# A change to a kernel

A Trainium2 kernel in raw Bass. Each change is traced through the code before it is run; then its result is given, and at the end why.

## The inputs

From the reference program:

~~~python
kernel_name = 'mk_gnn_resnorm_d4_gnn_r32_c984d5'
~~~

The reference program's inputs, by name, type and shape:

~~~text
x: float32 [3125, 32]
src: int32 [100000]
dst: int32 [100000]
edge_type_86: int32 [100000]
L0_gnn_weight: float32 [16, 32, 32]
L0_gnn_w_comp: float32 [86, 16]
L0_gnn_self_loop_weight: float32 [32, 32]
L0_gnn_A1_w: float32 [32, 32]
L0_gnn_A1_b: float32 [32]
L0_gnn_A2_w: float32 [32, 32]
L0_gnn_A2_b: float32 [32]
L0_gnn_rel_emb: float32 [86, 32]
L2_gnn_attn_w: float32 [64]
~~~

## The kernel

This version passes the check below. Parts that the changes do not touch are left out, as marked.

~~~python
from contextlib import ExitStack
from math import sqrt
import concourse.bass as bass
from concourse import mybir
F32, I32 = mybir.dt.float32, mybir.dt.int32
BF16, F16, FP8, U8 = mybir.dt.bfloat16, mybir.dt.float16, mybir.dt.float8e4, mybir.dt.uint8
ALU, ACT, AX = mybir.AluOpType, mybir.ActivationFunctionType, mybir.AxisListType
P = 128
NODES, FEAT = 3125, 32
BLOCKS = -(-NODES // P)
NODES_PAD = BLOCKS * P
EDGES = 100000
TILES = -(-EDGES // P)
RELS, BASES = 86, 16
ROW = 64
BANK = 512
CHUNKS = [(c, min(BANK, NODES - c)) for c in range(0, NODES, BANK)]
PER_BANK = BANK // ROW
STEPS, ALPHA = 10, 0.1
SLOPE, EPS = 0.01, 1e-5
FAR = 1e30
REL_ROW = FEAT + FEAT * FEAT
EDGE_COLS = 4
EDGES_PAD = TILES * P
SLOTS = 4
GROUPS = -(-TILES // SLOTS)
WINDOW = SLOTS * P
GROUPED = GROUPS * WINDOW
PAGE = 20
STARTS = (0, 1, 5, 9)
WIDTH = 11
HOTS = WIDTH + 1
PAIR_DSTS = (8, WIDTH, WIDTH, HOTS)
PAIRS = PAGE * BLOCKS
LINE = 7
LINES = GROUPS // LINE
BATCH = 4
BATCHES = GROUPS // BATCH
AHEAD = 21
SIDES = 14
PAGES = 8
DELAY = BATCH + 2
LINE_ROWS = 98
LINE_GROUPS = GROUPS // LINE_ROWS
NOWHERE = NODES_PAD - 1
ROWS_BY_SCALAR = 1
MIXES = BASES + 1
SCORED = FEAT + 1
REL_COLS = SCORED + BASES
SIDE = RELS + PAGE
PROJ = 2 * FEAT + SCORED
PROJ_AT, PROJ_PER_BANK = 100, 5
assert LINES * LINE == GROUPS == BATCHES * BATCH and PAIRS <= BANK and LINE_ROWS * LINE_GROUPS == GROUPS
ADJ_COLS = BLOCKS * P
ADJ_MAX = 16
PARTS = 2 * FEAT + 1
PART_SCALE = 128.0
SET = 4
SETS = -(-BLOCKS // SET)
SUM_AT = 72
SOFT = FEAT + 1
SOFT_SCALE = 8192.0
SOFT_PER_BANK = 7
MASKS = 4
SRC_NORM_MAX, DST_NORM_MAX = 0.945, 100.0
SUM_BANKS = 8 - SET
EARLY = 5 * SET
P_REL, P_SUM, P_MAX, P_SOFT, P_OUTDEG, P_PROP = range(6)
ROWS_GATHERED = {P_REL: 3, P_SUM: 1, P_MAX: 2, P_SOFT: 2, P_OUTDEG: 0, P_PROP: 1}
SUM_COLS = {P_REL: FEAT, P_SUM: FEAT + 1, P_SOFT: FEAT + 1, P_OUTDEG: 1, P_PROP: FEAT}
def rows_of(b):
    return min(P, NODES - b * P)
class Chain:
    def __init__(self, eng, sem):
        self.eng, self.sem, self.count, self.loops = eng, sem, 0, []
    def value(self):
        total = self.count
        for var, per_turn, _, _ in self.loops:
            total = var * per_turn + total
        return total
    def link(self, instruction):
        self.step(instruction)
        self.wait()
    def step(self, instruction):
        instruction.then_inc(self.sem, 1)
        self.count += 1
    def wait(self):
        self.eng.wait_ge(self.sem, self.value())
    def enter(self, var, turns, per_turn):
        self.loops.append((var, per_turn, turns, self.count))
    def leave(self):
        _, per_turn, turns, start = self.loops.pop()
        assert self.count - start == per_turn, (self.count - start, per_turn)
        self.count = start + turns * per_turn
class Carver:
    def __init__(self, whole, words):
        self.whole, self.words, self.at = whole, words, 0
    def cut(self, cols, dt=F32, n=P, n0=0):
        size = {F32: 4, I32: 4, BF16: 2, F16: 2, FP8: 1}[dt]
        words = -(-cols * size // 4)
        ap = self.whole[n0:n0 + n, self.at:self.at + words]
        self.at += words
        assert self.at <= self.words, (self.at, self.words)
        return (ap if dt == F32 else ap.bitcast(dt))[:, 0:cols]
def gnn(nc, x_pad, edges, src_cols, dst_cols, next_cols, bases, dst_rows_in, rel_rows_in, a1_rows, a2_rows, rel_emb_cols,
         weight, w_comp, w_comp_t, self_loop, a1_t, a2_t, rel_emb, attn_w, out):
    ctx = ExitStack()
    with ctx:
        def sb(name, shape, dt=F32):
            return ctx.enter_context(nc.sbuf_tensor(name, shape, dt))
        def sem(name):
            return ctx.enter_context(nc.semaphore(name))
        feat_table = nc.dram_tensor("feat_table", [NODES_PAD, ROW], F32, kind="Internal").ap()
        dst_table = nc.dram_tensor("dst_table", [NODES_PAD, FEAT], F32, kind="Internal").ap()
        dst_parts = nc.dram_tensor("dst_parts", [NODES_PAD, 3 * REL_COLS], BF16, kind="Internal").ap()
        line_table = nc.dram_tensor("line_table", [2, GROUPED], BF16, kind="Internal").ap()
        rel_table = nc.dram_tensor("rel_table", [RELS, REL_ROW], F32, kind="Internal").ap()
        x = sb("x", [P, BLOCKS, FEAT])
        rows = sb("rows", [P, BLOCKS, ROW])
        dst_rows = sb("dst_rows", [P, BLOCKS, FEAT])
        agg = sb("agg", [P, BLOCKS, FEAT + 1])
        work = sb("work", [P, BLOCKS, FEAT])
# ... lines 123 to 125 left out
        aggT = sb("aggT", [FEAT + 1, NODES_PAD])
# ... lines 127 to 134 left out
        mix = sb("mix", [P, MIXES, FEAT])
        rel_side = sb("rel_side", [RELS, REL_COLS])
        ident = sb("ident", [P, P])
# ... lines 138 to 145 left out
        ADJ_WORDS = -(-BLOCKS * ADJ_COLS // 4)
# ... lines 147 to 161 left out
        ARENA = 21650
        arena = sb("arena", [P, ARENA])
        stay = Carver(arena, ARENA)
        src_t = stay.cut(GROUPS * SLOTS, I32)
        base_t = stay.cut(GROUPS + 1, I32)
# ... lines 167 to 186 left out
        sweep = Carver(arena, ARENA)
        sweep.at = stay.at
# ... lines 189 to 195 left out
        mixed = sweep.cut(2 * SLOTS * HOTS * MIXES).rearrange("p (h k d m) -> p h k d m", h=2, k=SLOTS, d=HOTS)
        sumsT = sweep.cut(2 * BATCH * PAGE * MIXES).rearrange("p (h d m) -> p h d m", h=2, m=MIXES)
        squares = sweep.cut(PAIRS, BF16)
        page_fp8 = sweep.cut(PAGES * PAIRS, FP8)
        pages = page_fp8.rearrange("p (u b d) -> p u b d", u=PAGES, d=PAGE)
        page_bytes = page_fp8.bitcast(U8).rearrange("p (u b d) -> p u b d", u=PAGES, d=PAGE)
        agg_pages = sweep.cut(2 * BATCH * PAGE, n=FEAT).rearrange("p (h c) -> p h c", h=2)
        nothing = sweep.cut(BANK, BF16, n=1)
        square_sums = sweep.cut(GROUPS)
        COUNTS, FETCHED, MIXED, MOVED, SMALL = [bank * BANK for bank in (0, 2, 4, 6, 7)]
        dense = Carver(arena, ARENA)
        parts = dense.cut(2 * BLOCKS * (PARTS + 1), F16).rearrange("p (s b c) -> p s b c", s=2, b=BLOCKS)
        restart = dense.cut(BLOCKS * FEAT).rearrange("p (b f) -> p b f", b=BLOCKS)
# ... lines 209 to 222 left out
        def soft_at(j):
            return (4 + j // SOFT_PER_BANK) * BANK + j % SOFT_PER_BANK * 2 * SOFT
        ps = ctx.enter_context(nc.psum_tensor("ps", [P, 8 * BANK], F32))
        def ps_block(b, cols, n=P, first_bank=0):
            at = first_bank * BANK + b * ROW
            return ps[0:n, at:at + cols]
        def ps_blocks(cols, b0, b1, n=P):
            return ps[0:n, b0 * ROW:b1 * ROW].rearrange("p (b c) -> p b c", c=ROW)[:, :, 0:cols]
        def proj_at(b):
            return b // PROJ_PER_BANK * BANK + b % PROJ_PER_BANK * PROJ_AT
        def proj_blocks(n, first, last):
            banks = ps[:, n * BANK:n * BANK + PROJ_PER_BANK * PROJ_AT].rearrange("p (b c) -> p b c", c=PROJ_AT)
            return banks[:, :, first:last]
        def sum_at(n, k):
            return k * BANK if n == 0 else (SET + (n - 1) % SUM_BANKS) * BANK + k * SUM_AT
# ... lines 238 to 256 left out
        row_distances, row_hot_ready = sem("row_distances"), sem("row_hot_ready")
        pairs_ready, pairs_used = sem("pairs_ready"), sem("pairs_used")
        squared, counts_copied = sem("squared"), sem("counts_copied")
        score_ready, weight_ready = sem("score_ready"), sem("weight_ready")
        mixed_ready, mixed_used, sumsT_copied = sem("mixed_ready"), sem("mixed_used"), sem("sumsT_copied")
        moved_out, moved_copied, pages_moved = sem("moved_out"), sem("moved_copied"), sem("pages_moved")
        sweep_cleared = sem("sweep_cleared")
        sweep_steps = sem("sweep_steps")
        flags_counted, flags_summed = sem("flags_counted"), sem("flags_summed")
        dense_steps = sem("dense_steps")
        layer_sums, layer_nodes, layer_copied = sem("layer_sums"), sem("layer_nodes"), sem("layer_copied")
        d_root_in, d_root_out = sem("d_root_in"), sem("d_root_out")
        parts_ready, set_summed, set_read = sem("parts_ready"), sem("set_summed"), sem("set_read")
# ... lines 270 to 295 left out
        LOADS = 19
        EDGE_LOADS = 5
        CONSTANTS = 6
# ... lines 299 to 301 left out
        TABLES = {P_REL: 2, P_SUM: 3, P_MAX: 5, P_SOFT: 6, P_OUTDEG: 6, P_PROP: 7}
        def either(eng, if_sorted, if_counted, otherwise):
            eng.wait_ge(flag_ready, 1)
            with eng.If(eng.value_load(flags[0:1, 0:1], min_val=0, max_val=1) == 0):
                if_sorted()
            eng.wait_ge(flag_ready, 2)
            with eng.If(eng.value_load(flags[0:1, 1:2], min_val=0, max_val=1) == 0):
                if_counted()
            with eng.Else():
                otherwise()
        block = ctx.enter_context(nc.Block())
        @block.sync
        def _(sp):
# ... lines 315 to 333 left out
            sp.dma_start(dst_parts.rearrange("(b p) (j c) -> p b j c", p=P, j=3), q_parts).then_inc(parts_stored, 16)
            sp.wait_ge(rows_made, 1)
            sp.dma_start(feat_table.rearrange("(b p) c -> p b c", p=P), rows[:]).then_inc(rows_stored, 16)
            def run_sweep():
                sp.wait_ge(lines_stored, 16)
                sp.wait_ge(parts_stored, 16)
                for g in range(GROUPS):
                    if g % LINE == 0:
                        c = g // LINE
                        if c >= 2:
                            sp.wait_ge(fetched, (c - 1) * LINE)
                        of = slice(c * LINE * WINDOW, (c + 1) * LINE * WINDOW)
                        sp.dma_start(lines[0:RELS, c % 2, :], line_table[0:1, of].to_broadcast([RELS, LINE * WINDOW]))\
                          .then_inc(line_in[c % 2], 16)
                        sp.dma_start(lines[RELS:SIDE, c % 2, :], line_table[1:2, of].to_broadcast([PAGE, LINE * WINDOW]))\
                          .then_inc(line_in[c % 2], 16)
                    if g >= SIDES:
                        sp.wait_ge(fetched, g - SIDES + 1)
                    base = sp.value_load(base_t[0:1, g:g + 1], min_val=0, max_val=NODES_PAD - PAGE)
                    sp.dma_start(side[RELS:SIDE, g % SIDES].rearrange("d j c -> d (j c)"),
                                 dst_parts[bass.ds(base, PAGE), :]).then_inc(side_in[g % SIDES], 16)
            def run_dense():
                sp.wait_ge(result_ready, 1)
                sp.dma_start(out.rearrange("(b p) f -> p b f", p=P), x[:]).then_inc(stored, 16)
                sp.wait_ge(stored, 16)
            def run_general():
                sp.dma_start(rel_rows[:, 0:FEAT], rel_emb).then_inc(embedding_in, 16)
                table = feat_table.rearrange("(b p) c -> p b c", p=P)
                dtable = dst_table.rearrange("(b p) c -> p b c", p=P)
                def load_tiles(base):
                    with sp.Fori(0, TILES) as t:
                        sp.wait_ge(tile_done, t + (base + 1))
                        sp.dma_start(edge[:], edges[bass.ds(t * P, P), :]).then_inc(edge_in, 16)
                for p in range(P_PROP):
                    sp.wait_ge(table_ready[p], 1)
# ... lines 369 to 384 left out
        def _(pool):
            def numbers(to, pattern, base, step):
                pool.iota(to, pattern=pattern, base=base, channel_multiplier=step,
                          allow_small_or_imprecise_dtypes=True).then_inc(constants_made, 1)
            numbers(pair_no[:], [[1, HOTS * BLOCKS]], 0, 0)
            numbers(row_no[:], [[1, P]], 0, 0)
            numbers(hot_no[:], [[1, HOTS]], 0, 0)
            numbers(side_no[:, 0:1], [[1, 1]], 0, 1)
            pool.memset(ident[:], 0.0).then_inc(constants_made, 1)
            pool.wait_ge(constants_made, CONSTANTS - 1)
            pool.affine_select(out=ident[:], in_=ident[:], compare_op=ALU.not_equal, fill=1.0, base=0,
                               pattern=[[-1, P]], channel_multiplier=1).then_inc(constants_made, 1)
            def gather(to, table, index, done):
                pool.indirect_dma_start(to, None, table, bass.IndirectOffsetOnAxis(ap=index, axis=0)).then_inc(done, 16)
            def hold():
                pool.sem_inc(turns, 1)
            def gather_group(g):
                for t in range(g * SLOTS, min((g + 1) * SLOTS, TILES)):
                    gather(xp[:, g % AHEAD, t % SLOTS, 0:FEAT], x_pad, src_t[:, t:t + 1], gathered[g % AHEAD])
# ... lines 404 to 406 left out
            def run_sweep():
                for g in range(AHEAD, GROUPS):
                    pool.wait_ge(mixed_used, g - AHEAD + 1)
                    gather_group(g)
            def run_dense():
                pool.wait_ge(range_in, 1)
                pool.partition_all_reduce(spread_of[:, 1:2], spread_of[:, 0:1], P, bass.bass_isa.ReduceOp.max)\
                    .then_inc(range_out, 1)
            def run_general():
                pool.wait_ge(rows_stored, 16)
                pool.iota(node_no, pattern=[[1, NODES]], base=0, channel_multiplier=0,
                          allow_small_or_imprecise_dtypes=True).then_inc(general_made, 1)
                pool.iota(edge_no, pattern=[[1, 1]], base=1 - P, channel_multiplier=1,
                          allow_small_or_imprecise_dtypes=True).then_inc(general_made, 1)
                def gather_tiles(p, tile, step=None):
                    with pool.Fori(0, TILES) as t:
                        pool.wait_ge(edge_in, (t + tile) * 16 + 16)
                        hold()
                        gather(src_row[:], feat_table, edge[:, 0:1], rows_in[p])
                        if ROWS_GATHERED[p] >= 2:
                            gather(dst_row[:], dst_table, edge[:, 1:2], rows_in[p])
                        if ROWS_GATHERED[p] >= 3:
                            gather(rel_row[:], rel_table, edge[:, 2:3], rows_in[p])
# ... lines 430 to 450 left out
        def _(pe):
# ... lines 452 to 472 left out
            def run_sweep():
                pe.wait_ge(sweep_cleared, 1)
                def fetch(g):
                    c = g // LINE
                    pe.wait_ge(lines_ready, c + 1)
                    pe.wait_ge(side_in[g % SIDES], 16 * (g // SIDES + 1))
                    if g >= 2:
                        pe.wait_ge(mixed_ready, g - 1)
# ... lines 481 to 487 left out
                def clear(at, cols):
                    nc.tensor.matmul(ps[:, at:at + cols], nothing[:, 0:P], nothing[:, 0:cols], start=True, stop=False)
# ... lines 490 to 520 left out
                                              mixed[:, h, q, WIDTH, :], start=False, stop=False, tile_position=(0, q * FEAT))
                    mm.then_inc(mixed_used, 1)
                def times_bases(c):
                    pe.wait_ge(sumsT_copied, (c + 1) * BATCH)
                    pe.wait_ge(moved_copied, c)
                    for m in range(MIXES):
                        mm = nc.tensor.matmul(ps[0:FEAT, MOVED:MOVED + BATCH * PAGE], mix[:, m, :], sumsT[:, c % 2, :, m],
                                              start=(m == 0), stop=(m == MIXES - 1))
                    mm.then_inc(moved_out, 1)
                clear(COUNTS, PAIRS)
                clear(MIXED, PAGE * MIXES)
                fetch(0)
                count(0)
# ... lines 534 to 539 left out
                        times_bases(g // BATCH - 1)
                times_bases(BATCHES - 1)
                pe.wait_ge(flags_counted, 1)
                nc.tensor.matmul(ps[:, SMALL:SMALL + 1], ones[:], flag_parts[:, 0:1], start=True, stop=True)\
                  .then_inc(flags_summed, 1)
            def run_dense():
                def to_nodes(cols, nth):
                    for b in range(BLOCKS):
                        if b % 4 == 0:
                            pe.wait_ge(layer_copied, (nth - 1) * len(CHUNKS) + b // 4 + 1)
                        mm = nc.tensor.matmul(ps_block(b, cols, rows_of(b)), aggT[0:cols, b * P:b * P + rows_of(b)],
                                              ident[0:cols, 0:cols], start=True, stop=True)
                    mm.then_inc(layer_nodes, 1)
                def neighbour_sum(before, half, cols):
                    for n in range(SETS):
                        blocks = range(n * SET, min((n + 1) * SET, BLOCKS))
                        if n > SUM_BANKS:
                            pe.wait_ge(set_read, before + (n - SUM_BANKS + 1))
                        spans = [(0, EARLY), (EARLY, BLOCKS)] if n == 0 else [(0, BLOCKS)]
                        for first, last in spans:
                            for j in blocks:
                                at = sum_at(n, j % SET)
                                for b in range(first, last):
                                    if n == 0 and j == 0 and b % SET == 0:
                                        pe.wait_ge(parts_ready, before + (b // SET + 1))
                                    mm = nc.tensor.matmul(ps[:, at:at + cols], adj[:, b, j * P:(j + 1) * P],
                                                          parts[:, half, b, 0:cols],
                                                          start=(b == 0), stop=(b == BLOCKS - 1))
                        mm.then_inc(set_summed, 1)
                to_nodes(FEAT, 1)
                neighbour_sum(0, 1, PARTS)
                pe.wait_ge(s_dst_ready, 1)
                for b in range(BLOCKS):
                    mm = nc.tensor.matmul(ps[:, b * P:(b + 1) * P], s_dst[:, b:b + 1].to_broadcast([P, P]), ident[:],
                                          start=True, stop=True)
                    if b % 4 == 3 or b == BLOCKS - 1:
                        mm.then_inc(score_row_out, 1)
                pe.wait_ge(score_row_copied, len(CHUNKS))
                for at in range(0, BLOCKS, SOFT_PER_BANK):
                    nc.tensor.matmul(ps[:, soft_at(at):soft_at(at) + SOFT_PER_BANK * 2 * SOFT], zero_row[0:1, 0:P],
                                     zero_row[0:1, :], start=True, stop=False)
                pe.wait_ge(soft_parts_ready, 2)
                for b in range(BLOCKS):
                    for j in range(BLOCKS):
                        for h in range(2):
                            nc.tensor.matmul(ps[0:rows_of(j), soft_at(j) + SOFT:soft_at(j) + 2 * SOFT],
                                             adj[:, b, j * P:j * P + rows_of(j)], minus_small[:, b, h, :],
                                             start=False, stop=False)
                    pe.wait_ge(above_ready, b + 1)
                    for j in range(BLOCKS):
                        for h in range(2):
                            mm = nc.tensor.matmul(ps[0:rows_of(j), soft_at(j):soft_at(j) + 2 * SOFT],
                                                  above[:, b % MASKS, j * P:j * P + rows_of(j)],
                                                  soft_parts[:, b, h].rearrange("p e c -> p (e c)"), start=False, stop=False)
                    mm.then_inc(above_used, 1)
                for at in range(0, BLOCKS, SOFT_PER_BANK):
                    mm = nc.tensor.matmul(ps[:, soft_at(at):soft_at(at) + SOFT_PER_BANK * 2 * SOFT], zero_row[0:1, 0:P],
                                          zero_row[0:1, :], start=False, stop=True)
                mm.then_inc(soft_summed, 1)
                for s in range(STEPS):
                    neighbour_sum((s + 1) * SETS, s % 2, 2 * FEAT)
            def run_general():
# ... lines 602 to 606 left out
                def edge_sums(p, tile):
# ... lines 608 to 618 left out
                    mm.then_inc(sums_out, 1)
                def to_nodes(p, nth):
                    pe.wait_ge(sums_copied, nth)
                    cols = SUM_COLS[p]
                    for b in range(BLOCKS):
                        mm = nc.tensor.matmul(ps_block(b, cols, rows_of(b)), aggT[0:cols, b * P:b * P + rows_of(b)],
                                              ident[0:cols, 0:cols], start=True, stop=True)
                    mm.then_inc(nodes_out, 1)
                def top_to_nodes(nth):
                    pe.wait_ge(top_ready, nth)
                    for b in range(BLOCKS):
                        n = rows_of(b)
                        mm = nc.tensor.matmul(ps[0:n, b * P:(b + 1) * P], top_g[:, b * P:b * P + n], ident[:],
                                              start=True, stop=True)
                    mm.then_inc(top_out, 1)
# ... lines 634 to 659 left out
        def _(act):
# ... lines 661 to 663 left out
            a.copy(a12[:, 2 * FEAT:PROJ], ps[0:SCORED, SMALL:SMALL + SCORED])
            a.copy(rel_side[:, 0:SCORED], ps[0:RELS, SMALL + 64:SMALL + 64 + SCORED]).then_inc(small_copied, 1)
            a.copy(rows[:, :, 0:FEAT], x[:])
            for nth, c in enumerate(range(0, NODES_PAD, BANK)):
                w = min(BANK, NODES_PAD - c)
                act.wait_ge(xT_out, nth + 1)
                a.copy(xT[0:FEAT, c:c + w], ps[0:FEAT, c:c + w]).then_inc(xT_ready, 1)
            for n in range(BLOCKS // PROJ_PER_BANK):
                act.wait_ge(projected, n + 1)
                last = a.copy(q_whole[:, n * PROJ_PER_BANK:(n + 1) * PROJ_PER_BANK, :], proj_blocks(n, 2 * FEAT, PROJ))
            last.then_inc(q_made, 1)
            for n in range(BLOCKS // PROJ_PER_BANK):
                own = slice(n * PROJ_PER_BANK, (n + 1) * PROJ_PER_BANK)
                a.copy(rows[:, own, FEAT:ROW], proj_blocks(n, 0, FEAT))
                last = a.copy(dst_rows[:, own, :], proj_blocks(n, FEAT, 2 * FEAT))
            last.then_inc(rows_made, 1)
            def run_sweep():
                act.wait_ge(sweep_cleared, 1)
                def make_rows(g):
                    h = g % 2
                    if g >= 2:
                        act.wait_ge(pairs_used, g - 1)
                    for k in range(ROWS_BY_SCALAR):
                        last = a.activation(row_hot[:, h, k, :], row_no[:], ACT.Square, bias=row_f[:, g, k:k + 1], scale=-1.0)
                    last.then_inc(row_distances, 1)
                    act.wait_ge(row_distances, g + 1)
                    hot_rows = row_hot[:, h, 0:ROWS_BY_SCALAR].rearrange("p k v -> p (k v)")
                    a.activation(hot_rows, hot_rows, ACT.Relu, bias=1.0, scale=-1.0).then_inc(row_hot_ready, 1)
                def copy_counts(g):
                    act.wait_ge(pairs_used, g + 1)
                    at = COUNTS + g % 2 * BANK
                    a.activation(squares, ps[:, at:at + PAIRS], ACT.Square, accum_out=square_sums[:, g:g + 1])\
                     .then_inc(squared, 1)
                    if g >= PAGES:
                        act.wait_ge(pages_moved, 2 * (g - PAGES) + 2)
                    a.activation(pages[:, g % PAGES], ps[:, at:at + PAIRS].rearrange("p (d b) -> p b d", d=PAGE), ACT.Copy,
                                 saturate=False).then_inc(counts_copied, 1)
                    act.wait_ge(squared, g + 1)
                def copy_sums(g):
                    act.wait_ge(mixed_used, g + 1)
                    c, n = g // BATCH, g % BATCH
                    if n == 0 and c >= 2:
                        act.wait_ge(moved_out, c - 1)
                    at = MIXED + g % 2 * BANK
                    a.copy(sumsT[:, c % 2, n * PAGE:(n + 1) * PAGE, :].rearrange("p d m -> p (d m)"),
                           ps[:, at:at + PAGE * MIXES]).then_inc(sumsT_copied, 1)
                def copy_moved(c):
                    act.wait_ge(moved_out, c + 1)
                    if c >= 2:
                        act.wait_ge(pages_moved, 2 * (c - 1) * BATCH)
                    a.copy(agg_pages[:, c % 2, :], ps[0:FEAT, MOVED:MOVED + BATCH * PAGE]).then_inc(moved_copied, 1)
                def move_page(g):
                    base = act.value_load(base_t[0:1, g:g + 1], min_val=0, max_val=NODES_PAD - PAGE)
                    c, n = g // BATCH, g % BATCH
                    act.wait_ge(counts_copied, g + 1)
                    act.wait_ge(moved_copied, c + 1)
                    if g >= 1:
                        act.wait_ge(pages_moved, 2 * g)
                    a.activation(adj_bytes[:, :, bass.ds(base, PAGE)], page_bytes[:, g % PAGES], ACT.Copy)\
                     .then_inc(pages_moved, 1)
                    a.copy(aggT[0:FEAT, bass.ds(base, PAGE)], agg_pages[:, c % 2, n * PAGE:(n + 1) * PAGE])\
                     .then_inc(pages_moved, 1)
                make_rows(0)
                make_rows(1)
                for g in range(GROUPS):
                    act.wait_ge(score_ready, g + 1)
                    a.activation(weight_e[:, g % 2, :], score[:, g % 2, :], ACT.Tanh, scale=1.0 / sqrt(FEAT))\
                     .then_inc(weight_ready, 1)
                    if g + 2 < GROUPS:
                        make_rows(g + 2)
                    copy_counts(g)
                    if g >= 1:
                        copy_sums(g - 1)
                    if g >= DELAY:
                        if g % BATCH == DELAY % BATCH:
                            copy_moved((g - DELAY) // BATCH)
                        move_page(g - DELAY)
                copy_sums(GROUPS - 1)
                for g in range(GROUPS - DELAY, GROUPS):
                    if g % BATCH == 0:
                        copy_moved(g // BATCH)
                    move_page(g)
            def run_dense():
                def root(nth):
                    act.wait_ge(d_root_in, nth)
                    a.activation(stat[:, 2, :], stat[:, 1, :], ACT.Sqrt, bias=eps[:], scale=1.0 / FEAT)\
                     .then_inc(d_root_out, 1)
                root(1)
                root(2)
                for c, (at, w) in enumerate(CHUNKS):
                    act.wait_ge(score_row_out, c + 1)
                    a.copy(score_row[:, at:at + w], ps[:, at:at + w]).then_inc(score_row_copied, 1)
                act.wait_ge(arguments_ready, 1)
                a.activation(by_src[:, 0, :], level, ACT.Exp)
                a.activation(by_src[:, 1, :], level, ACT.Exp, scale=SLOPE)
                a.activation(by_dst.rearrange("p e b -> p (e b)"), by_dst.rearrange("p e b -> p (e b)"), ACT.Exp)\
                 .then_inc(factors_ready, 1)
                act.wait_ge(scaled_ready, 1)
                a.copy(soft_parts[:, :, 0].rearrange("p b e c -> p e b c"), scaled).then_inc(high_ready, 1)
                act.wait_ge(soft_parts_ready, 1)
                a.activation(minus_small, soft_parts[:, :, :, 1, :], ACT.Copy, scale=-1.0).then_inc(soft_parts_ready, 1)
                for b in range(BLOCKS):
                    a.activation(counted, adj[:, b, 0:NODES], ACT.Copy, accum_out=src_count[:, b:b + 1])\
                     .then_inc(degree_out, 1)
                    act.wait_ge(degree_out, b + 1)
                act.wait_ge(d_root_in, 3)
                a.activation(src_norm[:], src_norm[:], ACT.Sqrt)
                a.activation(dst_norm[:], dst_norm[:], ACT.Sqrt).then_inc(d_root_out, 1)
                root(4)
                root(5)
# ... lines 774 to 796 left out
        def _(dve):
# ... lines 798 to 800 left out
            def spread(per_node, cols):
                return per_node.unsqueeze(2).to_broadcast([P, BLOCKS, cols])
            def norm_start(link):
                link(v.tensor_reduce(stat[:, 0, :], x[:], AX.X, ALU.add))
                link(v.tensor_scalar(stat[:, 0, :], stat[:, 0, :], -1.0 / FEAT, None, ALU.mult))
                link(v.tensor_tensor(x[:], x[:], spread(stat[:, 0, :], FEAT), ALU.add))
                link(v.tensor_tensor(work[:], x[:], x[:], ALU.mult))
                link(v.tensor_reduce(stat[:, 1, :], work[:], AX.X, ALU.add))
            def norm_end(link):
                link(v.reciprocal(stat[:, 3, :], stat[:, 2, :]))
                link(v.tensor_tensor(x[:], x[:], spread(stat[:, 3, :], FEAT), ALU.mult))
            def split(link, whole, rest, to):
                link(v.tensor_copy(to[0], whole))
                link(v.tensor_tensor(rest, whole, to[0], ALU.subtract))
                link(v.tensor_copy(to[1], rest))
                link(v.tensor_tensor(to[2], rest, to[1], ALU.subtract))
# ... lines 817 to 891 left out
            def run_sweep():
# ... lines 893 to 898 left out
                def make_line(c):
                    dve.wait_ge(line_in[c % 2], 32 * (c // 2 + 1))
                    v.tensor_scalar(lines[:, c % 2, :], lines[:, c % 2, :], side_no[0:SIDE, 1:2], None, ALU.is_equal)\
                     .then_inc(lines_ready, 1)
                    n = [P, LINE * SLOTS, HOTS]
                    link(v.tensor_tensor(dst_hot[:, c % 2].rearrange("p g k d -> p (g k) d"),
                                         hot_no[:].unsqueeze(1).to_broadcast(n),
                                         dst_off[:, c * LINE:(c + 1) * LINE, :].rearrange("p g k -> p (g k)").unsqueeze(2)
                                         .to_broadcast(n), ALU.is_equal))
                def make_pairs(g):
                    h = g % 2
                    if g >= 2:
                        dve.wait_ge(pairs_used, g - 1)
                    for k in range(SLOTS):
                        if k >= ROWS_BY_SCALAR:
                            v.tensor_scalar(row_hot[:, h, k, :], row_no[:], row_f[:, g, k:k + 1], None, ALU.is_equal)
                        n = PAIR_DSTS[k] * BLOCKS
                        last = v.tensor_scalar(pair_hot[:, h, k, 0:n], pair_no[:, 0:n], pair_of[:, g, k:k + 1], None,
                                               ALU.is_equal)
                    last.then_inc(pairs_ready, 1)
                def fetched_of(g):
                    at = FETCHED + g % 2 * BANK
                    return ps[:, at:at + SLOTS * REL_COLS].rearrange("p (k c) -> p k c", k=SLOTS)
                def score_edges(g):
                    dve.wait_ge(fetched, g + 1)
                    tiles = min((g + 1) * SLOTS, TILES) - g * SLOTS
                    earlier = sum(min((n + 1) * SLOTS, TILES) - n * SLOTS for n in range(g % AHEAD, g, AHEAD))
                    dve.wait_ge(gathered[g % AHEAD], 16 * (earlier + tiles))
                    link(v.tensor_tensor(product, fetched_of(g)[:, :, 0:SCORED], xp[:, g % AHEAD], ALU.mult))
                    v.tensor_reduce(score[:, g % 2, :], product, AX.X, ALU.add).then_inc(score_ready, 1)
                def make_mixed(g):
                    own_hot = dst_hot[:, g // LINE % 2, g % LINE]
                    if g >= 2:
                        dve.wait_ge(mixed_used, g - 1)
                    v.tensor_tensor(mixed[:, g % 2, :, :, BASES], own_hot,
                                    is_last[:, g, :].unsqueeze(2).to_broadcast([P, SLOTS, HOTS]), ALU.mult)
                    dve.wait_ge(weight_ready, g + 1)
                    link(v.scalar_tensor_tensor(out=weighted, in0=weight_e[:, g % 2, :].unsqueeze(2)
                                                .to_broadcast([P, SLOTS, HOTS]), scalar=0.0, in1=own_hot,
                                                op0=ALU.max, op1=ALU.mult))
                    n = [P, SLOTS, HOTS, BASES]
                    v.tensor_tensor(mixed[:, g % 2, :, :, 0:BASES],
                                    fetched_of(g)[:, :, SCORED:REL_COLS].unsqueeze(2).to_broadcast(n),
                                    weighted.unsqueeze(3).to_broadcast(n), ALU.mult).then_inc(mixed_ready, 1)
# ... lines 943 to 945 left out
                    score_edges(g)
                    if g + 1 < GROUPS:
                        make_pairs(g + 1)
                    if g % LINE == 3 and g // LINE + 1 < LINES:
                        make_line(g // LINE + 1)
                    make_mixed(g)
                dve.wait_ge(pages_moved, 2 * GROUPS)
                link(v.tensor_reduce(flag_parts[:, 1:2], square_sums, AX.X, ALU.max))
                link(v.tensor_scalar(flag_parts[:, 0:1], flag_parts[:, 1:2], float(ADJ_MAX ** 2), None, ALU.is_gt))
                dve.sem_inc(flags_counted, 1)
                dve.wait_ge(flags_summed, 1)
                link(v.tensor_scalar(flag_parts[0:1, 3:4], ps[0:1, SMALL:SMALL + 1], 1.0, None, ALU.min))
                link(v.tensor_copy(flags[0:1, 1:2], flag_parts[0:1, 3:4]))
            def run_dense():
                chain = Chain(dve, dense_steps)
                link = chain.link
                def layer_norm(nth):
                    norm_start(link)
                    dve.sem_inc(d_root_in, 1)
                    dve.wait_ge(d_root_out, nth)
                    norm_end(link)
                def to_agg(cols, nth):
                    dve.wait_ge(layer_nodes, nth)
                    for b in range(0, BLOCKS - 1, PER_BANK):
                        link(v.tensor_copy(agg[:, b:b + PER_BANK, 0:cols], ps_blocks(cols, b, b + PER_BANK)))
                    n = rows_of(BLOCKS - 1)
                    link(v.tensor_copy(agg[0:n, BLOCKS - 1:BLOCKS, 0:cols], ps_blocks(cols, BLOCKS - 1, BLOCKS, n)))
                def chunk_blocks(c):
                    b0 = CHUNKS[c][0] // P
                    return b0, min(b0 + 4, BLOCKS), P if c + 1 < len(CHUNKS) else rows_of(BLOCKS - 1)
                def set_blocks(n):
                    return n * SET, min((n + 1) * SET, BLOCKS)
                def summed(n, cols):
                    b0, b1 = set_blocks(n)
                    to_next = BANK if n == 0 else SUM_AT
                    blocks = ps[:, sum_at(n, 0):sum_at(n, 0) + SET * to_next].rearrange("p (k c) -> p k c", c=to_next)
                    return blocks[:, 0:b1 - b0, cols]
                def both_parts(n):
                    return summed(n, slice(0, 2 * FEAT)).rearrange("p k (h f) -> p k f h", h=2)
                HIGH, LOW, COUNT = slice(0, FEAT), slice(FEAT, 2 * FEAT), slice(2 * FEAT, PARTS)
                dve.sem_inc(layer_copied, len(CHUNKS))
                link(v.memset(parts[:, 1, :, COUNT], 1.0))
                link(v.memset(zero_row, 0.0))
                to_agg(FEAT, 1)
                link(v.tensor_scalar(work[:], agg[:, :, 0:FEAT], 0.0, None, ALU.max))
                link(v.tensor_tensor(x[:], x[:], work[:], ALU.add))
                layer_norm(1)
                for n in range(SETS):
                    b0, b1 = set_blocks(n)
                    link(v.tensor_scalar(parts[:, 1, b0:b1, HIGH], x[:, b0:b1, :], PART_SCALE, None, ALU.mult))
# ... lines 996 to 1007 left out
                def own_scores(half, to):
                    w = attn[:, half * FEAT:(half + 1) * FEAT].unsqueeze(1).to_broadcast([P, BLOCKS, FEAT])
                    link(v.tensor_tensor(work[:], x[:], w, ALU.mult))
                    link(v.tensor_reduce(to, work[:], AX.X, ALU.add))
# ... lines 1012 to 1037 left out
                dve.sem_inc(soft_parts_ready, 1)
                dve.wait_ge(score_row_copied, len(CHUNKS))
                for b in range(BLOCKS):
                    if b >= MASKS:
# ... lines 1042 to 1070 left out
                def split_set(n, half):
                    b0, b1 = set_blocks(n)
                    link(v.tensor_copy(parts[:, half, b0:b1, HIGH], work[:, b0:b1, :]))
                    link(v.tensor_tensor(parts[:, half, b0:b1, LOW], work[:, b0:b1, :], parts[:, half, b0:b1, HIGH],
                                         ALU.subtract))
                    dve.sem_inc(parts_ready, 1)
                for n in range(SETS):
                    split_set(n, 0)
                def propagate(before, half):
                    for n in range(SETS):
                        b0, b1 = set_blocks(n)
                        new = work[:, b0:b1, :]
                        dve.wait_ge(set_summed, before + (n + 1))
                        link(v.tensor_reduce(new, both_parts(n), AX.X, ALU.add))
                        dve.sem_inc(set_read, 1)
                        link(v.tensor_tensor(new, new, keep[:, b0:b1].unsqueeze(2).to_broadcast([P, b1 - b0, FEAT]),
                                             ALU.mult))
                        link(v.tensor_tensor(new, new, restart[:, b0:b1, :], ALU.add))
                        split_set(n, 1 - half)
# ... lines 1090 to 1095 left out
            def run_general():
                chain = Chain(dve, general_steps)
                link = chain.link
                def layer_norm(_, roots):
                    norm_start(link)
                    dve.sem_inc(root_in, 1)
                    dve.wait_ge(root_out, roots)
                    norm_end(link)
                def sums_to_nodes(p, nth):
                    cols = SUM_COLS[p]
                    dve.wait_ge(sums_out, nth)
                    for c, w in CHUNKS:
                        link(v.tensor_copy(aggT[0:cols, c:c + w], ps[0:cols, c:c + w]))
# ... lines 1109 to 1116 left out
                def top_to_nodes(nth):
                    dve.sem_inc(top_ready, 1)
                    dve.wait_ge(top_out, nth)
                    for b in range(BLOCKS):
                        n = rows_of(b)
                        link(v.tensor_reduce(stat[0:n, 3, b:b + 1], ps[0:n, b * P:(b + 1) * P], AX.X, ALU.max))
                    dve.sem_inc(top_copied, 1)
                def one_hot():
                    link(v.tensor_copy(score_g[:, 2:3], edge[:, 1:2]))
                    link(v.tensor_scalar(hot[:], node_no[:], score_g[:, 2:3], None, ALU.is_equal))
# ... lines 1127 to 1181 left out
                def value_tiles(p):
                    with dve.Fori(0, TILES) as t:
                        chain.enter(t, TILES, 3)
                        dve.wait_ge(rows_in[p], t * 16 + 16)
                        link(v.tensor_copy(val[:, 0:FEAT], src_row[:, 0:FEAT]))
                        one_hot()
                        dve.sem_inc(tile_ready, 1)
                        chain.leave()
# ... lines 1190 to 1202 left out
                def edge_score():
                    link(v.tensor_tensor(score_g[:, 0:1], src_row[:, FEAT:FEAT + 1], dst_row[:, 0:1], ALU.add))
                    link(v.scalar_tensor_tensor(out=score_g[:, 3:4], in0=score_g[:, 0:1], scalar=SLOPE,
                                                in1=score_g[:, 0:1], op0=ALU.mult, op1=ALU.max))
# ... lines 1207 to 1259 left out
                PER_STEP = 3 * TILES + len(CHUNKS) + 4 + 3
# ... lines 1261 to 1281 left out
def kernel(**inputs):
# ... lines 1283 to 1295 left out
    after = np.full((GROUPED,), NOWHERE, np.int32)
# ... lines 1297 to 1299 left out
    def columns(of):
        return of.reshape(-1, P).T
    def with_bias(w, b):
        return np.concatenate([np.asarray(inputs[w]).T, np.asarray(inputs[b])[None]], 0)
# ... lines 1304 to 1319 left out
    aps = {k: nc.dram_tensor(k, a.shape, mybir.dt.from_np(a.dtype), kind="ExternalInput").ap()
           for k, a in arrays.items()}
    out = nc.dram_tensor("out", [NODES_PAD, FEAT], F32, kind="ExternalOutput").ap()
# ... lines 1323 to 1326 left out
~~~

## The check

Each version is built for the chip and then run in the instruction-level simulator with its race detector on. The run must end, and the outputs must be finite and agree with the reference within bounds. A version can fail by a data race, a semaphore race, a deadlock, NaN or inf, wrong values, a read of memory that it has not written, or a refusal by the build. The simulator fills memory that was never written with NaN and refuses most reads of bytes that still belong to an earlier tile.

## Change 1, to the kernel above

~~~diff
--- before.py
+++ after.py
@@ -39,7 +39,9 @@
 AHEAD = 21
 SIDES = 14
 PAGES = 8
-DELAY = BATCH + 2
+DELAY = 2
+ROW_PAGES = 6
+STORE_DELAY = SIDES + 10
 LINE_ROWS = 98
 LINE_GROUPS = GROUPS // LINE_ROWS
 NOWHERE = NODES_PAD - 1
@@ -113,6 +115,7 @@
         feat_table = nc.dram_tensor("feat_table", [NODES_PAD, ROW], F32, kind="Internal").ap()
         dst_table = nc.dram_tensor("dst_table", [NODES_PAD, FEAT], F32, kind="Internal").ap()
         dst_parts = nc.dram_tensor("dst_parts", [NODES_PAD, 3 * REL_COLS], BF16, kind="Internal").ap()
+        agg_table = nc.dram_tensor("agg_table", [NODES_PAD, FEAT], F32, kind="Internal").ap()
         line_table = nc.dram_tensor("line_table", [2, GROUPED], BF16, kind="Internal").ap()
         rel_table = nc.dram_tensor("rel_table", [RELS, REL_ROW], F32, kind="Internal").ap()
         x = sb("x", [P, BLOCKS, FEAT])
@@ -199,7 +202,7 @@
         page_fp8 = sweep.cut(PAGES * PAIRS, FP8)
         pages = page_fp8.rearrange("p (u b d) -> p u b d", u=PAGES, d=PAGE)
         page_bytes = page_fp8.bitcast(U8).rearrange("p (u b d) -> p u b d", u=PAGES, d=PAGE)
-        agg_pages = sweep.cut(2 * BATCH * PAGE, n=FEAT).rearrange("p (h c) -> p h c", h=2)
+        agg_rows = sweep.cut(ROW_PAGES * FEAT, n=BATCH * PAGE).rearrange("p (h f) -> p h f", f=FEAT)
         nothing = sweep.cut(BANK, BF16, n=1)
         square_sums = sweep.cut(GROUPS)
         COUNTS, FETCHED, MIXED, MOVED, SMALL = [bank * BANK for bank in (0, 2, 4, 6, 7)]
@@ -260,6 +263,7 @@
         score_ready, weight_ready = sem("score_ready"), sem("weight_ready")
         mixed_ready, mixed_used, sumsT_copied = sem("mixed_ready"), sem("mixed_used"), sem("sumsT_copied")
         moved_out, moved_copied, pages_moved = sem("moved_out"), sem("moved_copied"), sem("pages_moved")
+        rows_paged, agg_loaded = sem("rows_paged"), sem("agg_loaded")
         sweep_cleared = sem("sweep_cleared")
         sweep_steps = sem("sweep_steps")
         flags_counted, flags_summed = sem("flags_counted"), sem("flags_summed")
@@ -337,6 +341,14 @@
             def run_sweep():
                 sp.wait_ge(lines_stored, 16)
                 sp.wait_ge(parts_stored, 16)
+                def store_rows(g):
+                    c, n = g // BATCH, g % BATCH
+                    base = sp.value_load(base_t[0:1, g:g + 1], min_val=0, max_val=NODES_PAD - PAGE)
+                    sp.wait_ge(moved_copied, c + 1)
+                    if g >= 1:
+                        sp.wait_ge(rows_paged, 16 * g)
+                    sp.dma_start(agg_table[bass.ds(base, PAGE), :], agg_rows[n * PAGE:(n + 1) * PAGE, c % ROW_PAGES, :])\
+                      .then_inc(rows_paged, 16)
                 for g in range(GROUPS):
                     if g % LINE == 0:
                         c = g // LINE
@@ -352,6 +364,15 @@
                     base = sp.value_load(base_t[0:1, g:g + 1], min_val=0, max_val=NODES_PAD - PAGE)
                     sp.dma_start(side[RELS:SIDE, g % SIDES].rearrange("d j c -> d (j c)"),
                                  dst_parts[bass.ds(base, PAGE), :]).then_inc(side_in[g % SIDES], 16)
+                    if g >= STORE_DELAY:
+                        store_rows(g - STORE_DELAY)
+                for g in range(GROUPS - STORE_DELAY, GROUPS):
+                    store_rows(g)
+                sp.wait_ge(rows_paged, 16 * GROUPS)
+                sp.dma_start(agg[:, 0:BLOCKS - 1, 0:FEAT], agg_table[0:(BLOCKS - 1) * P, :].rearrange("(b p) f -> p b f", p=P))\
+                  .then_inc(agg_loaded, 16)
+                last = rows_of(BLOCKS - 1)
+                sp.dma_start(agg[0:last, BLOCKS - 1, 0:FEAT], agg_table[(BLOCKS - 1) * P:NODES, :]).then_inc(agg_loaded, 16)
             def run_dense():
                 sp.wait_ge(result_ready, 1)
                 sp.dma_start(out.rearrange("(b p) f -> p b f", p=P), x[:]).then_inc(stored, 16)
@@ -524,7 +545,7 @@
                     pe.wait_ge(sumsT_copied, (c + 1) * BATCH)
                     pe.wait_ge(moved_copied, c)
                     for m in range(MIXES):
-                        mm = nc.tensor.matmul(ps[0:FEAT, MOVED:MOVED + BATCH * PAGE], mix[:, m, :], sumsT[:, c % 2, :, m],
+                        mm = nc.tensor.matmul(ps[0:BATCH * PAGE, MOVED:MOVED + FEAT], sumsT[:, c % 2, :, m], mix[:, m, :],
                                               start=(m == 0), stop=(m == MIXES - 1))
                     mm.then_inc(moved_out, 1)
                 clear(COUNTS, PAIRS)
@@ -543,13 +564,6 @@
                 nc.tensor.matmul(ps[:, SMALL:SMALL + 1], ones[:], flag_parts[:, 0:1], start=True, stop=True)\
                   .then_inc(flags_summed, 1)
             def run_dense():
-                def to_nodes(cols, nth):
-                    for b in range(BLOCKS):
-                        if b % 4 == 0:
-                            pe.wait_ge(layer_copied, (nth - 1) * len(CHUNKS) + b // 4 + 1)
-                        mm = nc.tensor.matmul(ps_block(b, cols, rows_of(b)), aggT[0:cols, b * P:b * P + rows_of(b)],
-                                              ident[0:cols, 0:cols], start=True, stop=True)
-                    mm.then_inc(layer_nodes, 1)
                 def neighbour_sum(before, half, cols):
                     for n in range(SETS):
                         blocks = range(n * SET, min((n + 1) * SET, BLOCKS))
@@ -566,7 +580,6 @@
                                                           parts[:, half, b, 0:cols],
                                                           start=(b == 0), stop=(b == BLOCKS - 1))
                         mm.then_inc(set_summed, 1)
-                to_nodes(FEAT, 1)
                 neighbour_sum(0, 1, PARTS)
                 pe.wait_ge(s_dst_ready, 1)
                 for b in range(BLOCKS):
@@ -695,7 +708,7 @@
                     a.activation(squares, ps[:, at:at + PAIRS], ACT.Square, accum_out=square_sums[:, g:g + 1])\
                      .then_inc(squared, 1)
                     if g >= PAGES:
-                        act.wait_ge(pages_moved, 2 * (g - PAGES) + 2)
+                        act.wait_ge(pages_moved, g - PAGES + 1)
                     a.activation(pages[:, g % PAGES], ps[:, at:at + PAIRS].rearrange("p (d b) -> p b d", d=PAGE), ACT.Copy,
                                  saturate=False).then_inc(counts_copied, 1)
                     act.wait_ge(squared, g + 1)
@@ -709,19 +722,15 @@
                            ps[:, at:at + PAGE * MIXES]).then_inc(sumsT_copied, 1)
                 def copy_moved(c):
                     act.wait_ge(moved_out, c + 1)
-                    if c >= 2:
-                        act.wait_ge(pages_moved, 2 * (c - 1) * BATCH)
-                    a.copy(agg_pages[:, c % 2, :], ps[0:FEAT, MOVED:MOVED + BATCH * PAGE]).then_inc(moved_copied, 1)
+                    if c >= ROW_PAGES:
+                        act.wait_ge(rows_paged, 16 * BATCH * (c - ROW_PAGES + 1))
+                    a.copy(agg_rows[:, c % ROW_PAGES, :], ps[0:BATCH * PAGE, MOVED:MOVED + FEAT]).then_inc(moved_copied, 1)
                 def move_page(g):
                     base = act.value_load(base_t[0:1, g:g + 1], min_val=0, max_val=NODES_PAD - PAGE)
-                    c, n = g // BATCH, g % BATCH
                     act.wait_ge(counts_copied, g + 1)
-                    act.wait_ge(moved_copied, c + 1)
                     if g >= 1:
-                        act.wait_ge(pages_moved, 2 * g)
+                        act.wait_ge(pages_moved, g)
                     a.activation(adj_bytes[:, :, bass.ds(base, PAGE)], page_bytes[:, g % PAGES], ACT.Copy)\
-                     .then_inc(pages_moved, 1)
-                    a.copy(aggT[0:FEAT, bass.ds(base, PAGE)], agg_pages[:, c % 2, n * PAGE:(n + 1) * PAGE])\
                      .then_inc(pages_moved, 1)
                 make_rows(0)
                 make_rows(1)
@@ -734,15 +743,14 @@
                     copy_counts(g)
                     if g >= 1:
                         copy_sums(g - 1)
+                    if g % BATCH == 2 and g > BATCH:
+                        copy_moved(g // BATCH - 1)
                     if g >= DELAY:
-                        if g % BATCH == DELAY % BATCH:
-                            copy_moved((g - DELAY) // BATCH)
                         move_page(g - DELAY)
                 copy_sums(GROUPS - 1)
                 for g in range(GROUPS - DELAY, GROUPS):
-                    if g % BATCH == 0:
-                        copy_moved(g // BATCH)
                     move_page(g)
+                copy_moved(BATCHES - 1)
             def run_dense():
                 def root(nth):
                     act.wait_ge(d_root_in, nth)
@@ -949,7 +957,7 @@
                     if g % LINE == 3 and g // LINE + 1 < LINES:
                         make_line(g // LINE + 1)
                     make_mixed(g)
-                dve.wait_ge(pages_moved, 2 * GROUPS)
+                dve.wait_ge(pages_moved, GROUPS)
                 link(v.tensor_reduce(flag_parts[:, 1:2], square_sums, AX.X, ALU.max))
                 link(v.tensor_scalar(flag_parts[:, 0:1], flag_parts[:, 1:2], float(ADJ_MAX ** 2), None, ALU.is_gt))
                 dve.sem_inc(flags_counted, 1)
@@ -964,15 +972,6 @@
                     dve.sem_inc(d_root_in, 1)
                     dve.wait_ge(d_root_out, nth)
                     norm_end(link)
-                def to_agg(cols, nth):
-                    dve.wait_ge(layer_nodes, nth)
-                    for b in range(0, BLOCKS - 1, PER_BANK):
-                        link(v.tensor_copy(agg[:, b:b + PER_BANK, 0:cols], ps_blocks(cols, b, b + PER_BANK)))
-                    n = rows_of(BLOCKS - 1)
-                    link(v.tensor_copy(agg[0:n, BLOCKS - 1:BLOCKS, 0:cols], ps_blocks(cols, BLOCKS - 1, BLOCKS, n)))
-                def chunk_blocks(c):
-                    b0 = CHUNKS[c][0] // P
-                    return b0, min(b0 + 4, BLOCKS), P if c + 1 < len(CHUNKS) else rows_of(BLOCKS - 1)
                 def set_blocks(n):
                     return n * SET, min((n + 1) * SET, BLOCKS)
                 def summed(n, cols):
@@ -983,10 +982,9 @@
                 def both_parts(n):
                     return summed(n, slice(0, 2 * FEAT)).rearrange("p k (h f) -> p k f h", h=2)
                 HIGH, LOW, COUNT = slice(0, FEAT), slice(FEAT, 2 * FEAT), slice(2 * FEAT, PARTS)
-                dve.sem_inc(layer_copied, len(CHUNKS))
+                dve.wait_ge(agg_loaded, 32)
                 link(v.memset(parts[:, 1, :, COUNT], 1.0))
                 link(v.memset(zero_row, 0.0))
-                to_agg(FEAT, 1)
                 link(v.tensor_scalar(work[:], agg[:, :, 0:FEAT], 0.0, None, ALU.max))
                 link(v.tensor_tensor(x[:], x[:], work[:], ALU.add))
                 layer_norm(1)
~~~

### Trace

1. Hunks, in order.
 - Constants: `DELAY` goes from 6 to 2; `ROW_PAGES = 6` and `STORE_DELAY = 24` are new.
 - DRAM: new `agg_table` [3200, 32].
 - Arena: `agg_pages` (160 words, 32 partitions) becomes `agg_rows` (192 words, 80 partitions).
 - Semaphores: `rows_paged`, `agg_loaded`.
 - SP: `store_rows`, called 24 groups late, then a tail, then two loads into `agg`.
 - PE: `times_bases` swaps its operands, giving [80, 32] in bank 6; dense `to_nodes` goes.
 - ACT: `pages_moved` counts one per group; `copy_moved` writes `agg_rows`; the `aggT` copy goes.
 - DVE: waits `pages_moved` at `GROUPS`; `to_agg`, `chunk_blocks` and the `layer_copied` increment go; a wait on `agg_loaded` 32 comes in.

2. Numbers: TILES = 782, GROUPS = 196, BATCHES = 49, LINES = 28, BLOCKS = 25, and the last block has 3125 - 3072 = 53 rows.

3. Arena. `sweep` grows by 32 words (128 bytes per partition) under an unchanged `ARENA`. Other cuts are left out, so the total cannot be formed; growth is small.

4. The new matmul. `sumsT[:, c % 2, :, m]` is [128, 80] with step 17 and stationary; `mix[:, m, :]` is [128, 32] and moving; both are F32. The Trainium skill gives `lhsT.T @ rhs`, so the result is [80, 32], the transpose of the old one. It needs 128 bytes of one bank. `start=(m == 0)` clears bank 6 on quadrants 0 to 2; MIXED uses banks 4 and 5 and SMALL uses 7, so no other open group is hit. `pe.wait_ge(moved_copied, c)` keeps PE off bank 6 until batch c-1 is read.

5. ACT's schedule for `copy_moved`. Old: first at g = 6 with c = 0, last in the loop at g = 194 with c = 47. New: `g % BATCH == 2 and g > BATCH` gives g = 6, c = 6//4 - 1 = 0; g = 10, c = 1; g = 194, c = 47; then `copy_moved(BATCHES - 1)` is c = 48. These are the same points in the loop, after the same `copy_sums(g - 1)`. The PE call site is partly left out but not changed.

6. Pages with DELAY 2. At g = 2 `move_page(0)` waits `counts_copied` 1, already given. At g, `copy_counts(g)` reuses slot g % 8 and waits `pages_moved` g - 7; iteration g-1 issued `move_page(g - 3)`, so g - 2 is reachable. The tail moves 194 and 195, ending at 196, which is what DVE awaits. `act.wait_ge(pages_moved, g)` still serialises overlapping `adj_bytes` pages.

7. Can a late store be read after its slot is overwritten? `agg_rows` slot c % 6 is rewritten by c = 6 after `rows_paged` 16 * 4 * 1 = 64, meaning groups 0 to 3. For c = 48 the value is 2752, groups 0 to 171, exactly batch 42 and earlier. Each store first waits `16 * g`, so only one is in flight and a count of 16n cannot be filled by a later store. The Trainium skill warns that two DMAs in flight on one semaphore break such counts; that wait removes the case.

8. Overlapping pages in `agg_table`: group g overwrites rows that g-1 may have written. The same wait on `rows_paged` lands one DMA before the next is issued, so the final writer is the same as in the old `aggT` order. Sources start at partitions 0, 20, 40, 60, which is a DMA operand and names partitions through dim 0.

9. Could SP stall the loop? At SP iteration g the load for g is issued before store g-24, which needs `copy_moved((g-24)//4)`, done at ACT iteration at most g-18. For g = 24: store 0 needs ACT iteration 6, with side loads issued through 24 and lines through chunk 3. The lines side: DVE iteration 7k+3 needs chunk k+1, issued at SP iteration 7k+7, after store 7k-18, which needs ACT iteration at most 7k-12. That is earlier than DVE's point, so no cycle.

10. The reverse direction: ACT at 4c+6 waits for store 4c-21, issued at SP iteration 4c+3. That iteration needs `fetched` 4c-10, its chunk wait needs at most 4c-4, and ACT has already seen `score_ready` 4c+7. For c = 48 in the tail, store 171 is at SP iteration 195. Progress holds. Tail stores 172 to 195 then need `moved_copied` up to 49, which arrives.

11. Are all rows of `agg_table` written before the load? `sp.wait_ge(rows_paged, 16 * GROUPS)` covers every store. The load reads rows 0 to 3124. With 100000 edges on 3125 nodes, about 32 per node, a 512-edge group spans about 16 nodes and a page has 20, so consecutive pages should meet; group 195 starts near 3120 and reaches past 3124. How `base_t` is built is left out, as is any clearing of `aggT`. The printed code gives a self-loop only through `is_last`. A gap would read NaN; nothing printed shows one.

12. The loads into `agg`. First: [128, 24, 32] on both sides, with a row of 33 in the destination and contiguous runs of 32. Second: [53, 32]. Both add 16 and DVE waits 32, the total. `work` reads `agg[:, :, 0:FEAT]` on all partitions; rows 53 to 127 of block 24 were likewise not written by `to_agg`, so an earlier initialisation, in left-out lines, must supply them. If DVE made it, SP's loads follow through `mixed_ready`, `mixed_used`, `sumsT_copied`, `moved_out`, `moved_copied`.

13. Waits lost with the removed blocks. `to_nodes` had `layer_copied` and `to_agg` had `layer_nodes`. Dense PE now first meets `parts_ready` at `n == 0 and j == 0`, incremented by DVE after `agg_loaded`; that follows all stores, hence ACT's last read of bank 6. Before that increment DVE has also passed `pages_moved` 196, so counts banks are free.

14. Arena aliasing: dense `parts` may cover `agg_rows` while SP is still storing. `dve.wait_ge(agg_loaded, 32)` stands before the first memset, and `agg_loaded` follows all of `rows_paged`. ACT's dense part begins with `d_root_in`, also from DVE. Closed.

15. Names: `chunk_blocks` and dense `to_nodes` have no printed caller left; the general path defines its own `to_nodes`. Parts of `run_dense` and `run_sweep` are left out, so an unseen use cannot be excluded. SP's extra `value_load` has the form it already uses on `base_t`.

16. Weighing: the riskiest access is the DRAM page store, overlapping and reused through six slots. The `rows_paged` wait before each issue and ACT's wait on `16 * BATCH * (c - ROW_PAGES + 1)` close it. What remains is page coverage and unseen lines. The forecast is a pass.

Verdict before the run: it passes the check (chance of passing: 83 in 100).

### Result

The version passed the check. It also gave the right result on a Trainium2 chip.

## Why change 1 passed

A near version failed with a data race:

~~~text
RaceCondition: Single-core race (core 0)
WRITE(arena) without proper synchronization with prior op READ(arena) which is SP_sequencer instruction #2108, but this WRITE is only synchronized with SP_sequencer instructions through #2101.
Prior Instruction I-5857 :  SP TensorLoad out=[R[SP_tmp_load_arena_5856]] in=[dt.int32@arena_set+956:[[21650, 1], [1, 1]]] 
Current Instruction I-36146 : DVE Memset out=[dt.float16@arena_set+1714:[[43300, 128], [66, 25]]] mode=Const constant=15360  update:S[dense_steps]++1
~~~

From that version to this one:

~~~diff
--- before.py
+++ after.py
@@ -983,7 +983,7 @@
                     return summed(n, slice(0, 2 * FEAT)).rearrange("p k (h f) -> p k f h", h=2)
                 HIGH, LOW, COUNT = slice(0, FEAT), slice(FEAT, 2 * FEAT), slice(2 * FEAT, PARTS)
+                dve.wait_ge(agg_loaded, 32)
                 link(v.memset(parts[:, 1, :, COUNT], 1.0))
                 link(v.memset(zero_row, 0.0))
-                dve.wait_ge(agg_loaded, 32)
                 link(v.tensor_scalar(work[:], agg[:, :, 0:FEAT], 0.0, None, ALU.max))
                 link(v.tensor_tensor(x[:], x[:], work[:], ALU.add))
~~~

The easiest place to break is the dense memset over `base_t`. `dense = Carver(arena, ARENA)` starts at word 0, so `parts` takes 2 × 25 × 66 fp16 elements, 1650 words. `src_t` takes words 0 to 783 and `base_t` words 784 to 980, inside that range.

The change makes SP read `base_t` late: the tail `for g in range(GROUPS - STORE_DELAY, GROUPS)` runs `sp.value_load` for groups 172 to 195. The message shows the clash in the near version. The TensorLoad reads word 956, index 172, the first tail group. The memset I-36146 starts at fp16 element 1714 with step 66; its fourth column is 1912, the low half of word 956.

Here `dve.wait_ge(agg_loaded, 32)` stands before that memset. SP issues the `agg` loads only after every tail load and `sp.wait_ge(rows_paged, 16 * GROUPS)`, so the reads come first. The near version waited only after both memsets.

Before the change the same memset was safe: SP's last `base_t` read preceded its `side_in` DMA, then PE's `fetch` and DVE's `fetched` wait; ACT's reads preceded `pages_moved`. The rule, that a write needs an ordered path from an earlier read on another engine, is the message's.

The trace in hindsight. The forecast was right. Step 14 decided it, quoting the closing line and its place before the first memset, but for the wrong bytes. Its "dense `parts` may cover `agg_rows`" is false: `parts` ends at word 1650, while `agg_rows` lies past at least 981 + 1632 + 2720 = 5333 words (`base_t`'s end, `mixed`, `sumsT`). The bytes at stake are `base_t`, read by the tail `value_load`; step 15 looked only at that load's form. Step 16 therefore named another access as riskiest. Steps 3, 11, 12 and 15 rested on left-out lines, step 11 also on an estimate of page coverage. The pass settles, for the tested inputs, the doubts over space, page coverage, the unwritten rows of `agg` and unseen uses of removed names.

To carry over. When a change adds late reads of an arena region, register loads of an index table included, compute which later overlay covers those words, and check that the overlay's first write waits on something that shows the last read complete, as the `agg` loads, issued after every tail load and after the wait on `rows_paged`, do here.
